# A change to a kernel

A Trainium2 kernel in raw Bass. Each change is traced through the code before it is run; then its result is given, and at the end why.

## The inputs

From the reference program:

~~~python
kernel_name = 'mk_flamingo_gated_d1_seqx_r8_08fc00'
~~~

The reference program's inputs, by name, type and shape:

~~~text
x: float32 [64, 128, 128]
ctx_768: float32 [64, 77, 96]
g_xattn: float32 [1]
g_ffn: float32 [1]
L0_xattn_Wq: float32 [128, 128]
L0_xattn_bq: float32 [128]
L0_xattn_Wk: float32 [96, 128]
L0_xattn_bk: float32 [128]
L0_xattn_Wv: float32 [96, 128]
L0_xattn_bv: float32 [128]
L0_xattn_Wo: float32 [128, 128]
L0_xattn_bo: float32 [128]
L0_ffn_router_w: float32 [32, 128]
L0_ffn_router_bias: float32 [32]
L0_ffn_gate_w: float32 [32, 128, 128]
L0_ffn_up_w: float32 [32, 128, 128]
L0_ffn_down_w: float32 [32, 128, 128]
L0_ffn_sgate_w: float32 [512, 128]
L0_ffn_sup_w: float32 [512, 128]
L0_ffn_sdown_w: float32 [128, 512]
~~~

## The kernel

This version passes the check below. Parts that the changes do not touch are left out, as marked.

~~~python
from contextlib import ExitStack
import concourse.bass as bass
from concourse import mybir
F32 = mybir.dt.float32
BF16 = mybir.dt.bfloat16
U32 = mybir.dt.uint32
I32 = mybir.dt.int32
ALU = mybir.AluOpType
ACT = mybir.ActivationFunctionType
AX_X = mybir.AxisListType.X
B, T, D = 64, 128, 128
NKV, CKV = 77, 96
NH = 16
HD = D // NH
CLAMP = 10000.0
EPS = 1e-5
E, H = 32, 128
TOPK = 4
HS = 512
NS = HS // 128
TOKENS = B * T
CHUNKS = B // 4
EARLY = 1
MID = 11
ROW = D + 2
STRIDE = TOKENS + 128
DUMMY = E * STRIDE
XROWS = DUMMY + 128
TILES = 288
U3 = 18
X_PARTS = (2, 14, 16, 32)
TG = TILES // U3
EAT = 20
TW = EAT + U3 + 6
EHALF = 12
PER = 2
DEEP = 3
UNIT_AT = (1, 5, 9, 13)
PADS_SP = 16
NOWHERE = 1 << 20
C_ID, C_TRI, C_ONE, C_IOTA, C_EOFF, C_T, C_DEST, C_STEP, C_PADD, C_P, C_MASK, C_IND, C_TIND, C_END = (
    0, 128, 256, 384, 416, 448, 469, 473, 477, 478, 479, 483, 491, 499)
W_Q, W_O, W_R, W_SG, W_SU, W_SD, W_END = 0, 128, 256, 288, 800, 1312, 1824
V_RB, V_BO, V_BQ, V_GX, V_GF, V_END = 0, 32, 160, 161, 162, 163
GH = 4
NG = NH // GH
GK = GH * NKV
CH = GK // 128
TAIL = GK - 128 * CH
FILLS = NG * CH // 4 + 1
GC = GH * HD + GH
GS = 4 * GC
def build(nc, x, ctxT, wkv, wts, vecs, consts, gu, dn, out):
    x_rows = nc.dram_tensor("x_rows", (XROWS, ROW), F32).ap()
    y_rows = nc.dram_tensor("y_rows", (TOKENS * TOPK, D), F32).ap()
    tab_dram = nc.dram_tensor("tab_dram", (TG, TW), I32).ap()
    with ExitStack() as stack:
        def sb(name, shape, dt=F32):
            return stack.enter_context(nc.sbuf_tensor(name, shape, dt))
        def sem(name):
            return stack.enter_context(nc.semaphore(name))
        def sems(name, n=2):
            return [sem(f"{name}{i}") for i in range(n)]
        cst = sb("cst", [128, C_END])
# ... lines 65 to 68 left out
        w_t = moe[:, 0:U3 * 2 * H].rearrange("p (u c) -> p u c", u=U3)
        w_dn = sb("w_dn", [128, E * D])
# ... lines 71 to 118 left out
        slotf = sb("slotf", [128, TOPK])
        slot = sb("slot", [128, 2, TOPK], U32)
        dest = sb("dest", [128, 2, TOPK])
        cnt = sb("cnt", [128, E])
# ... lines 123 to 129 left out
        et = sb("et", [128, U3 + 3])
        valid = sb("valid", [128, U3])
        oht = sb("oht", [128, U3, E])
        srow = sb("srow", [128, U3])
        trow = sb("trow", [128, U3])
        row2 = sb("row2", [128, U3])
        tab = sb("tab", [128, TW], I32)
        basei = sb("basei", [1, E], I32)
        tab_sb = sb("tab_sb", [1, TG * TW], I32)
        pad = sb("pad", [128, ROW])
        xin = sb("xin", [128, U3, ROW])
        xT = sb("xT", [128, 2, 128])
        sg = sb("sg", [128, DEEP, H])
        hT = sb("hT", [128, DEEP, 128])
        y_sb = sb("y_sb", [128, U3, D])
        ssg = sb("ssg", [128, 2, 512])
        hs = sb("hs", [128, 2, 512])
        yld = moe[:, :].rearrange("p (s q k d) -> p s q k d", s=4, q=4, k=TOPK)
        ps = stack.enter_context(nc.psum_tensor("ps", [128, 8, 512], F32))
        bank = [ps[:, i, :] for i in range(8)]
        ps_p, ps_o, ps_f, ps_b = bank[4:8]
        ps_xT, ps_gu, ps_dn, ps_g, ps_u, ps_y = bank[0], bank[1:4], bank[4], bank[5], bank[6], bank[7]
        ov = ps[:, 5:7, :].rearrange("p b n -> p (b n)")[:, 0:NG * GS].rearrange("p (g c) -> p g c", c=GS)
        s_cst, s_w, s_vec, s_wkv, s_moe = sem("s_cst"), sem("s_w"), sem("s_vec"), sem("s_wkv"), sem("s_moe")
        s_x = sems("s_x", 4)
        s_zero, s_tg, s_eps, s_bq, s_b2g = (sem(n) for n in ("s_zero", "s_tg", "s_eps", "s_bq", "s_b2g"))
        s_tri, s_base0, s_dest0, s_pad = sem("s_tri"), sem("s_base0"), sem("s_dest0"), sem("s_pad")
        ctx_in, sent = sems("ctx_in"), sems("sent")
        names = ("st1_d mv1_d lv1_d rs1_d xc_d xn_d xnT_p xnT_d kv_p kv_d q_p q_d vt_p vt_d s_p mx_d mxc_d diff_d relu_d "
                 "pt_p pt_d pv_p rden_d on_d oT_p oT_d y_p xb_d x1_d st2_d mv2_d lv2_d rs2_d x2_d x2T_p x2T_d x2Ta_d "
                 "lg_p lg_d top_d ntop_d idx_d idxf_d oh_d pre_p pos_d base_d prod_d slotf_d slot_d e4_d "
                 "rse_d gate_d pidx_d dest_d")
        S = {n: sem(n) for n in names.split()}
        (st1_d, mv1_d, lv1_d, rs1_d, xc_d, xn_d, xnT_p, xnT_d, kv_p, kv_d, q_p, q_d, vt_p, vt_d, s_p, mx_d, mxc_d, diff_d,
         relu_d, pt_p, pt_d, pv_p, rden_d, on_d, oT_p, oT_d, y_p, xb_d, x1_d, st2_d, mv2_d, lv2_d, rs2_d,
         x2_d, x2T_p, x2T_d, x2Ta_d, lg_p, lg_d, top_d, ntop_d, idx_d, idxf_d, oh_d, pre_p, pos_d, base_d, prod_d,
         slotf_d, slot_d, e4_d, rse_d, gate_d, pidx_d, dest_d) = S.values()
        t_step, t_tab, t_store, t_load, t_padded, t_padded2, t_basei = (sem(n) for n in (
            "t_step", "t_tab", "t_store", "t_load", "t_padded", "t_padded2", "t_basei"))
        xin_in, y_sent = sems("xin_in", U3), sems("y_sent", U3)
        xT_p, xT_d, gu_p, sg_d, hT_d, dn_p, y_d = (sems(n, PER) for n in (
            "xT_p", "xT_d", "gu_p", "sg_d", "hT_d", "dn_p", "y_d"))
        yld_in, out_sent = sems("yld_in", 4), sems("out_sent")
        sg_p, ssg_d, hs_d, sy_p, take_d, acc_d = (sem(n) for n in ("sg_p", "ssg_d", "hs_d", "sy_p", "take_d", "acc_d"))
        def need(eng, s, count):
            if not isinstance(count, int) or count > 0:
                eng.wait_ge(s, count)
        passed = sem("passed")
        half_d = sem("half_d")
        def need_first(eng, s, count):
            need(eng, s, count)
            if not isinstance(count, int):
                eng.sem_inc(passed, 1)
        def pipeline(eng, step):
            for i in range(-2, 4):
                step(i, i % 2, lambda k, i=i: 0 <= i + k < B)
            with eng.Fori(1, B // 4 - 1) as j:
                for u in range(4):
                    step(4 * j + u, u % 2, lambda k: True)
            for i in range(B - 4, B + 3):
                step(i, i % 2, lambda k, i=i: 0 <= i + k < B)
        def upto(m, u, each, slots=2):
            return each * ((m - u) // slots) if isinstance(m, int) else each // slots * (m - u)
        def counts(eng, j, last=0, dma=False):
            per_body, each = (1, 32) if dma else (U3 // PER, 1)
            return [None] * dma + [each * (per_body * j + k) if isinstance(j, int) else eng.to_reg(each * (per_body * j + k))
                    for k in range(0 if dma else -1, last + 1)]
        def tile_done(eng, places, n, u):
            need(eng, places[u % len(places)], n[u // len(places) + 2])
        def after(ins, places, n, u):
            count = n[u // len(places) + 2]
            return ins._wait_ge(places[u % len(places)], count)
        def bodies(body, fori):
            body(0, first=True)
            with fori(1, 7) as j:
                body(j, chunk=EARLY - 1)
            body(7)
            with fori(8, 13) as j:
                body(j, chunk=EARLY - 2)
            with fori(13, TG - 1) as j:
                body(j)
            body(TG - 1, last=True)
        def numbers(eng, numbers_sb, at, n, top):
            return nc.values_load_multi_w_load_instructions(
                numbers_sb[0:1, bass.ds(at, n)], engines=[eng.engine], min_val=0, max_val=top,
                skip_runtime_bounds_check_because="the table is computed within its bounds")[1]
        block = stack.enter_context(nc.Block())
        @block.sync
        def _(sp):
            xv = x.rearrange("b t d -> t b d")
            def load_x(q):
                first, n = sum(X_PARTS[:q]), X_PARTS[q]
                sp.dma_start(x_all[:, first * D:(first + n) * D].rearrange("p (b d) -> p b d", d=D),
                             xv[:, first:first + n, :]).then_inc(s_x[q], 16)
            def load_ctx(m, u):
                sp.dma_start(ctx_sb[:, u, :], ctxT[:, bass.ds(m * NKV, NKV)]).then_inc(ctx_in[u], 16)
            load_x(0)
            sp.dma_start(vec[:, :], vecs).then_inc(s_vec, 16)
            sp.dma_start(cst[:, :], consts).then_inc(s_cst, 16)
            sp.dma_start(wkv_sb[:, :], wkv).then_inc(s_wkv, 16)
            load_ctx(0, 0)
            sp.dma_start(w[:, 0:W_SG], wts[:, 0:W_SG]).then_inc(s_w, 16)
            load_ctx(1, 1)
            load_x(1)
            sp.wait_ge(s_pad, 3)
            sp.dma_start(x_rows[DUMMY:DUMMY + 128, :], pad[:, :]).then_inc(t_padded, 16)
            half = E * H
            later = {0: lambda: load_x(2),
                     1: lambda: load_x(3),
                     B - 4: lambda: sp.dma_start(w[:, W_SG:], wts[:, W_SG:]).then_inc(s_moe, 16),
                     B - 3: lambda: sp.dma_start(w_dn[:, :], dn).then_inc(s_moe, 16)}
            def step(i, u, has):
                if has(2) and not (isinstance(i, int) and i < 0):
                    need(sp, kv_p, i + 1)
                    load_ctx(i + 2, u)
                if isinstance(i, int) and i in later:
                    later[i]()
            pipeline(sp, step)
            sp.wait_ge(t_basei, 1)
            def paddings(e):
                for first in numbers(sp, basei, 4 * e, 4, XROWS - 128):
                    sp.dma_start(x_rows[bass.ds(first, 128), :], pad[:, :]).then_inc(t_padded, 16)
            with sp.Fori(0, PADS_SP // 4 - 1) as e:
                paddings(e)
            sp.wait_ge(t_tab, 2)
            sp.dma_start(tab_dram, tab[0:TG, :]).then_inc(t_store, 16)
            paddings(PADS_SP // 4 - 1)
            sp.wait_ge(t_store, 16)
            sp.dma_start(tab_sb[:, :], tab_dram.rearrange("(o n) k -> o (n k)", o=1)).then_inc(t_load, 16)
            sp.wait_ge(t_load, 16)
            sp.wait_ge(t_padded, 16 * (PADS_SP + 1))
            sp.wait_ge(t_padded2, 16 * (E - PADS_SP))
            for u in range(2):
                sp.wait_ge(sent[u], 64 * (B // 2))
            def load_tiles(j, begin=0, end=U3):
                firsts = numbers(sp, tab_sb, j * TW + begin, end - begin, XROWS - 128)
                es = numbers(sp, tab_sb, j * TW + EAT + begin, end - begin + 3, E - 1)
                for u in range(begin, end):
                    need(sp, y_sent[u], 16 * j)
                    sp.dma_start(w_t[:, u, :], gu[:, bass.ds(es[u - begin + 3] * (2 * H), 2 * H)]).then_inc(xin_in[u], 16)
                    sp.dma_start(xin[:, u, :], x_rows[bass.ds(firsts[u - begin], 128), :]).then_inc(xin_in[u], 16)
            load_tiles(0, 0, 4)
            load_tiles(0, 4, U3)
            with sp.Fori(1, TG) as j:
                load_tiles(j)
            for u in range(U3):
                sp.wait_ge(y_sent[u], 16 * TG)
            yv = y_rows.rearrange("(t p k) d -> p t (k d)", p=T, k=TOPK)
            outv = out.rearrange("b t d -> t b d")
            def load_y(c, v):
                if c >= 4:
                    sp.wait_ge(acc_d, c - 3)
                sp.dma_start(yld[:, v, :, :, :].rearrange("p q k d -> p q (k d)"),
                             yv[:, 4 * c:4 * c + 4, :]).then_inc(yld_in[v], 16)
            def store(c, v):
                sp.wait_ge(acc_d, c + 1)
                sp.dma_start(outv[:, 4 * c:4 * c + 4, :],
                             x_all[:, 4 * c * D:4 * (c + 1) * D].rearrange("p (q d) -> p q d", d=D)).then_inc(
                                 out_sent[v], 16)
# ... lines 289 to 291 left out
                store(c, c % 2)
                if c + 4 < CHUNKS:
                    load_y(c + 4, c % 4)
            for v in range(2):
                sp.wait_ge(out_sent[v], 16 * (CHUNKS // 2))
        @block.gpsimd
        def _(pool):
            pool.wait_ge(s_cst, 16)
            nc.gpsimd.tensor_copy(dest[:, 1, :], cst[:, C_DEST:C_DEST + TOPK]).then_inc(s_dest0, 1)
            nc.gpsimd.memset(pad[:, :], 0.0).then_inc(s_pad, 1)
            pool.wait_ge(s_pad, 1)
            nc.gpsimd.tensor_copy(pad[:, D:D + 1].bitcast(U32), cst[:, C_PADD:C_PADD + 1]).then_inc(s_pad, 2)
            pool.wait_ge(s_b2g, 1)
            pool.wait_ge(s_dest0, 1)
            def step(i, u, has):
                o = 1 - u
                if isinstance(i, int) and i in (-2, 0, 3):
                    for q in {-2: (0,), 0: (1,), 3: (2, 3)}[i]:
                        pool.wait_ge(s_x[q], 16)
                if has(0):
                    need_first(pool, xn_d, i + 1)
                    xi = x_all[:, bass.ds(i * D, D)]
                    nc.gpsimd.tensor_tensor(xi, xi, bias2[:, :], ALU.add).then_inc(xb_d, 1)
                if has(2):
                    m = i + 2
                    need(pool, rs1_d, m + 1)
                    need(pool, xnT_p, m - 1)
                    need_first(pool, xn_d, m)
                    nc.gpsimd.tensor_tensor(xc[:, :], x_all[:, bass.ds(m * D, D)],
                                            mv1[:, u, 0:1].broadcast_to([128, D]), ALU.subtract).then_inc(xc_d, 1)
                    need(pool, xc_d, m + 1)
                    nc.gpsimd.tensor_tensor(xn[:, u, :], xc[:, :], rs1[:, u:u + 1].broadcast_to([128, D]),
                                            ALU.mult).then_inc(xn_d, 1)
                if has(-3):
                    m, v = i - 3, o
                    need(pool, pos_d, m + 1)
                    nc.gpsimd.tensor_tensor(prod[:, :, :], onehot[:, :, :],
                                            pos[:, :].unsqueeze(1).broadcast_to([128, TOPK, E]),
                                            ALU.mult).then_inc(prod_d, 1)
                    need(pool, sent[v], upto(m, v, 64))
                    need_first(pool, dest_d, m)
                    nc.gpsimd.tensor_copy(payload[:, v, :, D:D + 1].rearrange("p k o -> p (k o)").bitcast(U32),
                                          dest[:, 1 - v, :]).then_inc(pidx_d, 1)
                    need(pool, pidx_d, m + 1)
                    nc.gpsimd.tensor_tensor(dest[:, v, :], dest[:, 1 - v, :], cst[:, C_STEP:C_STEP + TOPK],
                                            ALU.add).then_inc(dest_d, 1)
                    need_first(pool, slot_d, m + 1)
                    for k in range(TOPK):
                        nc.gpsimd.indirect_dma_start(
                            x_rows, bass.IndirectOffsetOnAxis(ap=slot[:, v, k:k + 1], axis=0),
                            payload[:, v, k, :], None).then_inc(sent[v], 16)
            pipeline(pool, step)
            def scatter(n, u):
                need_first(pool, y_d[u % PER], n[u // PER + 2])
                nc.gpsimd.indirect_dma_start(
                    y_rows, bass.IndirectOffsetOnAxis(ap=xin[:, u, D:D + 1].bitcast(U32), axis=0), y_sb[:, u, :], None,
                    bounds_check=TOKENS * TOPK - 1, oob_is_err=False).then_inc(y_sent[u], 16)
            with pool.Fori(0, TG) as j:
                n = counts(pool, j, U3 // PER)
                for u in range(U3):
                    scatter(n, u)
        @block.scalar
        def _(act):
# ... lines 355 to 361 left out
            def step(i, u, has):
                o = 1 - u
                def relu(n):
                    p = prob[:, u, 2 * n:2 * n + 2, 0:128 * CH]
                    need(act, diff_d, 2 * i + n + 1)
                    nc.scalar.activation(p, p, ACT.Relu, scale=-1.0).then_inc(relu_d, 1)
                def relu_tails():
                    need(act, diff_d, 2 * i)
                    need(act, pt_p, FILLS * (i - 1))
                    nc.scalar.activation(ptail[:, o, :, 0:TAIL], prob[:, o, :, 128 * CH:GK], ACT.Relu,
                                         scale=-1.0).then_inc(relu_d, 1)
                def fill(f):
                    n = 4 if f < FILLS - 1 else NG // 2
                    need(act, pt_p, FILLS * (i - 1) + f + 1)
                    need(act, pv_p, FILLS * (i - 2) + f + 1)
                    nc.scalar.activation(pT[:, f, 0:n, :].rearrange("p a b -> p (a b)"), ps_p[:, 0:n * T], ACT.Exp,
                                         scale=-1.0).then_inc(pt_d, 1)
# ... lines 379 to 433 left out
                if has(-2):
                    need(act, x2T_p, i - 1)
                    need(act, lg_p, i - 2)
                    nc.scalar.copy(x2T[:, :], ps_b[:, 0:T]).then_inc(x2T_d, 1)
                    nc.scalar.copy(x2T_all[:, bass.ds((i - 2) * T, T)], ps_b[:, 0:T]).then_inc(x2Ta_d, 1)
            pipeline(act, step)
            nc.scalar.preload_act_table(ACT.Silu)
            def ssilu(n, u):
                need(act, sg_p, 2 * n + 1)
                need(act, hs_d, n - 1)
                nc.scalar.activation(ssg[:, u % 2, :], bank[u % 2][:, :], ACT.Silu).then_inc(ssg_d, 1)
            act.wait_ge(t_basei, 1)
            for n in range(4 * EARLY):
                for first in numbers(act, basei, PADS_SP + 4 * n, 4, XROWS - 128):
                    act.dma_start(x_rows[bass.ds(first, 128), :], pad[:, :]).then_inc(t_padded2, 16)
                ssilu(n, n % 4)
            def evac(n, u):
                tile_done(act, xT_p, n, u)
                nc.scalar.copy(xT[:, u % 2, :], ps_xT[:, 0:128]).then_inc(xT_d[u % PER], 1)
            def silu(n, u):
                tile_done(act, gu_p, n, u)
                nc.scalar.activation(sg[:, u % DEEP, :], ps_gu[u % DEEP][:, 0:H], ACT.Silu).then_inc(sg_d[u % PER], 1)
            def mixed_silu(c, k):
                unit = 4 * c + k
                need(act, sg_p, 2 * unit + 1)
                need(act, hs_d, unit - 1)
                nc.scalar.activation(ssg[:, k % 2, :], ps_g[:, :], ACT.Silu).then_inc(ssg_d, 1)
            def body(j, first=False, last=False, chunk=None):
                n = counts(act, j, U3 // PER + 1)
                for u in range(U3):
                    silu(n, u)
                    if not (last and u >= U3 - 2):
                        evac(n, u + 2)
                    if chunk is not None and u in UNIT_AT:
                        mixed_silu(j + chunk, UNIT_AT.index(u))
            for u in range(2):
                evac(counts(act, 0, 1), u)
            bodies(body, act.Fori)
            with act.Fori(EARLY + MID, CHUNKS) as j:
                for u in range(4):
                    ssilu(4 * j + u, u)
        @block.vector
        def _(dve):
            nc.vector.memset(ptail[:, :, :, :], 0.0).then_inc(s_zero, 1)
# ... lines 478 to 480 left out
            dve.wait_ge(s_cst, 16)
            nc.vector.tensor_copy(tri[:, :], cst[:, C_TRI:C_TRI + 128]).then_inc(s_tri, 1)
            nc.vector.tensor_copy(ones[:, :], cst[:, C_ONE:C_ONE + 128]).then_inc(s_tri, 1)
            nc.vector.tensor_copy(base[:, 0, :], cst[:, C_EOFF:C_EOFF + E]).then_inc(s_base0, 1)
            dve.wait_ge(s_zero, 2)
            for n in range(2):
                for g in range(NG):
                    nc.vector.tensor_copy(vt[:, n, :, g, GH * HD:GC],
                                          cst[:, C_IND:C_IND + CH * GH].rearrange("p (c a) -> p c a", c=CH))
                for g in range(NG // 2):
                    r = nc.vector.tensor_copy(vtail[:, n, g, :, GH * HD:GC],
# ... lines 492 to 494 left out
            dve.wait_ge(s_tg, 1)
            nc.vector.tensor_scalar(bias2[:, :], vec[:, V_BO:V_BO + D], tg[:, 0:1], None, ALU.mult).then_inc(s_b2g, 1)
            dve.wait_ge(s_base0, 1)
            mask = cst[:, C_MASK:C_MASK + GH].unsqueeze(1).unsqueeze(3).broadcast_to([128, 2, GH, NKV])
            def step(i, u, has):
# ... lines 500 to 508 left out
                if has(2):
                    m = i + 2
                    nc.vector.bn_stats(st1[:, u, :], x_all[:, bass.ds(m * D, D)]).then_inc(st1_d, 1)
                if has(-2):
                    need(dve, rden_d, i - 1)
# ... lines 514 to 523 left out
                def maxima(n):
                    need(dve, s_p, 2 * i + n + 1)
                    nc.vector.reduce_max(mx[:, 2 * GH * n:2 * GH * (n + 1)].rearrange("p (g a) -> p g a", a=GH),
                                         ps[:, 2 * n:2 * n + 2, 0:GK].rearrange("p g (a k) -> p g a k", k=NKV),
                                         AX_X).then_inc(mx_d, 1)
# ... lines 529 to 541 left out
                if has(-3):
# ... lines 543 to 546 left out
                    need(dve, top_d, m + 1)
                    nc.vector.tensor_scalar(ntop[:, :], top[:, 0:1], -1.0, None, ALU.mult).then_inc(ntop_d, 1)
                    nc.vector.max_index(idx[:, :], top[:, :], lg[:, :]).then_inc(idx_d, 1)
                if has(0):
# ... lines 551 to 565 left out
                def difference(n):
                    nc.vector.scalar_tensor_tensor(
                        out=prob[:, u, 2 * n:2 * n + 2, :].rearrange("p g (a k) -> p g a k", a=GH),
                        in0=ps[:, 2 * n:2 * n + 2, 0:GK].rearrange("p g (a k) -> p g a k", k=NKV), scalar=-CLAMP,
                        in1=mxc[:, 2 * GH * n:2 * GH * (n + 1)].rearrange("p (g a) -> p g a", a=GH).unsqueeze(
                            3).broadcast_to([128, 2, GH, NKV]),
                        op0=ALU.max, op1=ALU.subtract).then_inc(diff_d, 1)
# ... lines 573 to 615 left out
            def shared_hidden(n, u):
                need(dve, ssg_d, n + 1)
                need(dve, sg_p, 2 * n + 2)
                need(dve, sy_p, 4 * (n - 1))
                nc.vector.tensor_tensor(hs[:, u % 2, :], ssg[:, u % 2, :], bank[2 + u % 2][:, :],
                                        ALU.mult).then_inc(hs_d, 1)
            def take(c):
                for q in range(4):
                    xq = x_all[:, bass.ds((4 * c + q) * D, D)]
                    need(dve, sy_p, 16 * c + 12 + q + 1)
                    nc.vector.scalar_tensor_tensor(out=xq, in0=bank[4 + q][:, 0:D], scalar=tg[:, 1:2], in1=xq,
                                                   op0=ALU.mult, op1=ALU.add).then_inc(take_d, 1)
            steps = [0]
            def link(ins):
                steps[0] += 1
                ins.then_inc(t_step, 1)
                dve.wait_ge(t_step, steps[0])
# ... lines 633 to 646 left out
            wide = [128, U3 + 3, E]
            link(nc.vector.tensor_tensor(past[:, :, :], tnum.unsqueeze(2).broadcast_to(wide),
                                         ends[:, :].unsqueeze(1).broadcast_to(wide), ALU.is_ge))
            link(nc.vector.reduce_sum(et[:, :], past[:, :, :], AX_X))
            nc.vector.tensor_scalar(tab[:, EAT:EAT + U3 + 3], et[:, :], float(E - 1), None, ALU.min).then_inc(t_tab, 1)
            shared_hidden(0, 0)
            half = [128, U3, E]
            link(nc.vector.tensor_scalar(valid[:, :], et[:, 3:], float(E), None, ALU.is_lt))
            link(nc.vector.tensor_tensor(oht[:, :, :], iota.unsqueeze(1).broadcast_to(half),
                                         et[:, 3:].unsqueeze(2).broadcast_to(half), ALU.is_equal))
            link(nc.vector.tensor_tensor(past[:, 0:U3, :], oht[:, :, :],
                                         adj[:, :].unsqueeze(1).broadcast_to(half), ALU.mult))
            link(nc.vector.reduce_sum(srow[:, :], past[:, 0:U3, :], AX_X))
            link(nc.vector.tensor_scalar(trow[:, :], tnum[:, 3:], 128.0, float(-DUMMY), ALU.mult, ALU.add))
            link(nc.vector.tensor_tensor(row2[:, :], trow[:, :], valid[:, :], ALU.mult))
            link(nc.vector.tensor_tensor(trow[:, :], row2[:, :], srow[:, :], ALU.add))
            nc.vector.tensor_scalar(tab[:, 0:U3], trow[:, :], float(DUMMY), None, ALU.add).then_inc(t_tab, 1)
            for n in range(1, 4 * EARLY):
                shared_hidden(n, n % 4)
                if n % 4 == 0:
                    take(n // 4 - 1)
            take(EARLY - 1)
            def hidden(n, u):
                tile_done(dve, sg_d, n, u)
                nc.vector.tensor_tensor(hT[:, u % DEEP, :], sg[:, u % DEEP, :], ps_gu[u % DEEP][:, H:2 * H],
                                        ALU.mult).then_inc(hT_d[u % PER], 1)
            def result(n, u):
                tile_done(dve, dn_p, n, u)
                nc.vector.tensor_scalar(y_sb[:, u % U3, :], ps_dn[:, 0:D], xin[:, u % U3, D + 1:ROW], None,
                                        ALU.mult).then_inc(y_d[u % PER], 1)
            def mixed_hidden(c, k):
                unit = 4 * c + k
                need(dve, ssg_d, unit + 1)
                need(dve, sg_p, 2 * unit + 2)
                need(dve, sy_p, 4 * (unit - 1))
                nc.vector.tensor_tensor(hs[:, k % 2, :], ssg[:, k % 2, :], ps_u[:, :], ALU.mult).then_inc(hs_d, 1)
            def mixed_take(c):
                xs = x_all[:, bass.ds(c * 4 * D, 4 * D)]
                need(dve, sy_p, 16 * c + 16)
                nc.vector.scalar_tensor_tensor(out=xs, in0=ps_y[:, :], scalar=tg[:, 1:2], in1=xs,
                                               op0=ALU.mult, op1=ALU.add).then_inc(take_d, 4)
            def body(j, first=False, last=False, chunk=None):
                n = counts(dve, j, U3 // PER)
                for u in range(U3):
                    if not (first and u < 3):
                        result(n, u - 3)
                    hidden(n, u)
                    if chunk is not None and u - 1 in UNIT_AT:
                        mixed_hidden(j + chunk, UNIT_AT.index(u - 1))
                if chunk is not None:
                    mixed_take(j + chunk)
            bodies(body, dve.Fori)
            for u in range(3):
                result(counts(dve, TG), u - 3)
            def combine(c):
                dve.wait_ge(yld_in[c % 4], 16 * (c // 4 + 1))
                dve.wait_ge(take_d, 4 * (c + 1))
                xs = x_all[:, 4 * c * D:4 * (c + 1) * D].rearrange("p (q d) -> p q d", d=D)
                two, one = yld[:, c % 4, :, 0:2, :], yld[:, c % 4, :, 0, :]
                nc.vector.tensor_tensor(two, two, yld[:, c % 4, :, 2:4, :], ALU.add).then_inc(half_d, 1)
                dve.wait_ge(half_d, 2 * c + 1)
                nc.vector.tensor_tensor(one, one, yld[:, c % 4, :, 1, :], ALU.add).then_inc(half_d, 1)
                dve.wait_ge(half_d, 2 * c + 2)
                nc.vector.tensor_tensor(xs, xs, one, ALU.add).then_inc(acc_d, 1)
            late = EARLY + MID
            ready = 0
            for n in range(4 * late, B):
                shared_hidden(n, n % 4)
                if n % 4 == 0 and n > 4 * late:
                    take(n // 4 - 1)
                if n >= 4 * late + 4 and ready < n // 4:
                    combine(ready)
                    ready += 1
# ... lines 720 to 723 left out
        def _(pe):
# ... lines 725 to 730 left out
            def step(i, u, has):
# ... lines 732 to 765 left out
                def keys_values():
                    if has(1):
                        m = i + 1
                        need(pe, ctx_in[o], upto(m, o, 16) + 16)
                        need(pe, vt_d, m)
                        for n in range(2):
                            r = nc.tensor.matmul(ps_f[:, n * NKV:(n + 1) * NKV], wkv_sb[:, n * D:(n + 1) * D], ctx_sb[:, o, :],
                                                 start=True, stop=True)
                        r.then_inc(kv_p, 1)
# ... lines 775 to 785 left out
                if has(-3):
                    need(pe, x2_d, i - 2)
                    need(pe, base_d, i - 3)
                    nc.tensor.transpose(ps_b[:, 0:T], payload[:, o, 0, 0:D], ident).then_inc(x2T_p, 1)
                keys_values()
                if has(-1):
                    turn(0)
                if has(-3):
                    need(pe, x2Ta_d, i - 2)
                    nc.tensor.matmul(ps_b[:, 0:E], x2T[:, :], w[:, W_R:W_R + E], start=True,
                                     stop=True).then_inc(lg_p, 1)
                if has(1):
                    need(pe, kv_d, i + 2)
                    need(pe, xn_d, i + 2)
                    nc.tensor.transpose(ps_f[:, 0:T], xn[:, o, :], ident).then_inc(xnT_p, 1)
                if has(-2):
                    need(pe, on_d, i - 1)
                    need(pe, lg_d, i - 2)
                    nc.tensor.transpose(ps_b[:, 0:T], o_sb[:, :], ident).then_inc(oT_p, 1)
                if has(-1):
                    turn(1)
                if has(1):
                    need(pe, xnT_d, i + 2)
                    nc.tensor.matmul(ps_f[:, 0:T], w[:, W_Q:W_Q + D], xnT[:, o, :], start=True,
                                     stop=True).then_inc(q_p, 1)
                if has(-2):
                    need(pe, oT_d, i - 1)
                    nc.tensor.matmul(ps_b[:, 0:D], oT[:, :], w[:, W_O:W_O + D], start=True, stop=True).then_inc(y_p, 1)
                if has(-1):
                    context(0)
# ... lines 816 to 840 left out
            def shared_up(c, n, u):
                need(pe, ssg_d, n - 1)
                need(pe, hs_d, n - 1)
                for which, (at, bk) in enumerate(((W_SG, u % 2), (W_SU, 2 + u % 2))):
                    nc.tensor.matmul(bank[bk][:, :], w[:, at + 128 * u:at + 128 * (u + 1)],
                                     x2T_all[:, bass.ds(c * 512, 512)], start=True, stop=True).then_inc(sg_p, 1)
            def shared_down(n, u):
                need(pe, hs_d, n + 1)
                for q in range(4):
                    if u == 0:
                        need(pe, take_d, n - 4 + q + 1)
                    nc.tensor.matmul(bank[4 + q][:, 0:D], hs[:, u % 2, q * 128:(q + 1) * 128],
                                     w[:, W_SD + 128 * u:W_SD + 128 * (u + 1)], start=u == 0,
                                     stop=u == NS - 1).then_inc(sy_p, 1)
# ... lines 855 to 857 left out
            shared_up(0, 0, 0)
            for n in range(1, 4 * EARLY):
                shared_up(n // 4, n, n % 4)
                shared_down(n - 1, (n - 1) % 4)
            shared_down(4 * EARLY - 1, 3)
            pe.wait_ge(take_d, 4 * EARLY)
            pe.wait_ge(t_load, 16)
            def turn_x(n16, n, u):
                if u > 0:
                    tile_done(pe, xT_d, n, u - 1)
                after(nc.tensor.transpose(ps_xT[:, 0:128], xin[:, u % U3, 0:D], ident),
                      xin_in, n16, u).then_inc(xT_p[u % PER], 1)
            def gate_up(n, u):
                after(nc.tensor.matmul(ps_gu[u % DEEP][:, 0:H], w_t[:, u % U3, 0:H], xT[:, u % 2, :],
                                       start=True, stop=True), xT_d, n, u)
                nc.tensor.matmul(ps_gu[u % DEEP][:, H:2 * H], w_t[:, u % U3, H:2 * H], xT[:, u % 2, :],
                                 start=True, stop=True).then_inc(gu_p[u % PER], 1)
            def down(n, u, e):
                tile_done(pe, y_d, n, u - 1)
                after(nc.tensor.matmul(ps_dn[:, 0:D], hT[:, u % DEEP, :], w_dn[:, bass.ds(e * D, D)], start=True,
                                       stop=True), hT_d, n, u).then_inc(dn_p[u % PER], 1)
            def units(c, k):
                unit = 4 * c + k
                return unit if isinstance(unit, int) else pe.to_reg(unit)
            def mixed_gate(c, k):
                unit = units(c, k)
                nc.tensor.matmul(ps_g[:, :], w[:, W_SG + 128 * k:W_SG + 128 * (k + 1)],
                                 x2T_all[:, bass.ds(c * 512, 512)], start=True,
                                 stop=True)._wait_ge(ssg_d, unit).then_inc(sg_p, 1)
            def mixed_up(c, k):
                unit = units(c, k)
                nc.tensor.matmul(ps_u[:, :], w[:, W_SU + 128 * k:W_SU + 128 * (k + 1)],
                                 x2T_all[:, bass.ds(c * 512, 512)], start=True,
                                 stop=True)._wait_ge(hs_d, unit).then_inc(sg_p, 1)
            def mixed_down(c, k):
                unit = 4 * c + k
                need(pe, hs_d, unit + 1)
                if k == 0:
                    need(pe, take_d, unit)
                for q in range(4):
                    nc.tensor.matmul(ps_y[:, q * D:(q + 1) * D], hs[:, k % 2, q * 128:(q + 1) * 128],
                                     w[:, W_SD + 128 * k:W_SD + 128 * (k + 1)], start=k == 0 and q == 0,
                                     stop=k == NS - 1 and q == 3).then_inc(sy_p, 1)
            def body(j, first=False, last=False, chunk=None):
                es = numbers(pe, tab_sb, j * TW + EAT, EHALF, E - 1)
                n, n16 = counts(pe, j, U3 // PER + 1), counts(pe, j, 2, dma=True)
                for u in range(U3):
                    if not (first and u < 3):
                        down(n, u - 3, es[u])
                    gate_up(n, u)
                    if chunk is not None and u in UNIT_AT:
                        mixed_gate(j + chunk, UNIT_AT.index(u))
                    if chunk is not None and u - 1 in UNIT_AT:
                        mixed_up(j + chunk, UNIT_AT.index(u - 1))
                    if not (last and u >= U3 - 2):
                        turn_x(n16, n, u + 2)
                    if chunk is not None and u - 3 in UNIT_AT:
                        mixed_down(j + chunk, UNIT_AT.index(u - 3))
                    if u == EHALF - 3:
                        es = es + numbers(pe, tab_sb, j * TW + EAT + EHALF, U3 + 3 - EHALF, E - 1)
                if last:
                    n = counts(pe, j, U3 // PER)
                    for u in range(U3 - 3, U3):
                        down(n, u, es[u + 3])
            for u in range(2):
                turn_x(counts(pe, 0, 1, dma=True), counts(pe, 0, 1), u)
            bodies(body, pe.Fori)
            for u in range(PER):
                pe.wait_ge(y_d[u], TILES // PER)
            pe.wait_ge(take_d, 4 * (EARLY + MID))
            first = 4 * (EARLY + MID)
            shared_up(EARLY + MID, first, 0)
            for n in range(first + 1, B):
                shared_up(n // 4, n, n % 4)
                shared_down(n - 1, (n - 1) % 4)
            shared_down(B - 1, 3)
def kernel(**inp):
    import numpy as np
    import concourse.bacc as bacc
    from concourse.bass_utils import run_bass_kernel_spmd as run
    def arr(name):
        return np.asarray(inp[name])
    def rep(v):
        return np.broadcast_to(v, (128, v.size))
    p = np.arange(128)
    f = np.float32
# ... lines 944 to 978 left out
    aps = [nc.dram_tensor(f"in_{k}", v.shape, mybir.dt.from_np(v.dtype), kind="ExternalInput").ap()
           for k, v in ins.items()]
    out = nc.dram_tensor("out", (B, T, D), F32, kind="ExternalOutput").ap()
# ... lines 982 to 985 left out
~~~

## The check

Each version is built for the chip and then run in the instruction-level simulator with its race detector on. The run must end, and the outputs must be finite and agree with the reference within bounds. A version can fail by a data race, a semaphore race, a deadlock, NaN or inf, wrong values, a read of memory that it has not written, or a refusal by the build. The simulator fills memory that was never written with NaN and refuses most reads of bytes that still belong to an earlier tile.

## Change 1, to the kernel above

~~~diff
--- before.py
+++ after.py
@@ -21,7 +21,7 @@
 TOKENS = B * T
 CHUNKS = B // 4
 EARLY = 1
-MID = 11
+MID = 10
 ROW = D + 2
 STRIDE = TOKENS + 128
 DUMMY = E * STRIDE
@@ -136,7 +136,7 @@
         tab = sb("tab", [128, TW], I32)
         basei = sb("basei", [1, E], I32)
         tab_sb = sb("tab_sb", [1, TG * TW], I32)
-        pad = sb("pad", [128, ROW])
+        pad = sb("pad", [128, 8, ROW])
         xin = sb("xin", [128, U3, ROW])
         xT = sb("xT", [128, 2, 128])
         sg = sb("sg", [128, DEEP, H])
@@ -148,7 +148,7 @@
         ps = stack.enter_context(nc.psum_tensor("ps", [128, 8, 512], F32))
         bank = [ps[:, i, :] for i in range(8)]
         ps_p, ps_o, ps_f, ps_b = bank[4:8]
-        ps_xT, ps_gu, ps_dn, ps_g, ps_u, ps_y = bank[0], bank[1:4], bank[4], bank[5], bank[6], bank[7]
+        ps_xT, ps_gu, ps_dn, ps_g, ps_u, ps_y = bank[0], bank[1:3], bank[3:5], bank[5], bank[6], bank[7]
         ov = ps[:, 5:7, :].rearrange("p b n -> p (b n)")[:, 0:NG * GS].rearrange("p (g c) -> p g c", c=GS)
         s_cst, s_w, s_vec, s_wkv, s_moe = sem("s_cst"), sem("s_w"), sem("s_vec"), sem("s_wkv"), sem("s_moe")
         s_x = sems("s_x", 4)
@@ -192,27 +192,28 @@
             return each * ((m - u) // slots) if isinstance(m, int) else each // slots * (m - u)
         def counts(eng, j, last=0, dma=False):
             per_body, each = (1, 32) if dma else (U3 // PER, 1)
-            return [None] * dma + [each * (per_body * j + k) if isinstance(j, int) else eng.to_reg(each * (per_body * j + k))
-                    for k in range(0 if dma else -1, last + 1)]
+            return [None] * (2 * dma) + [each * (per_body * j + k) if isinstance(j, int) else eng.to_reg(each * (per_body * j + k))
+                    for k in range(0 if dma else -2, last + 1)]
         def tile_done(eng, places, n, u):
-            need(eng, places[u % len(places)], n[u // len(places) + 2])
+            need(eng, places[u % len(places)], n[u // len(places) + 3])
         def after(ins, places, n, u):
-            count = n[u // len(places) + 2]
+            count = n[u // len(places) + 3]
             return ins._wait_ge(places[u % len(places)], count)
         def bodies(body, fori):
             body(0, first=True)
-            with fori(1, 7) as j:
-                body(j, chunk=EARLY - 1)
-            body(7)
-            with fori(8, 13) as j:
-                body(j, chunk=EARLY - 2)
-            with fori(13, TG - 1) as j:
-                body(j)
+            with fori(0, (TG - 4) // 3) as t:
+                body(3 * t + 1, chunk=EARLY + 2 * t)
+                body(3 * t + 2, chunk=EARLY + 2 * t + 1)
+                body(3 * t + 3)
+            with fori(TG - 3, TG - 1) as j:
+                body(j, chunk=EARLY + MID + 1 - TG + j)
             body(TG - 1, last=True)
         def numbers(eng, numbers_sb, at, n, top):
             return nc.values_load_multi_w_load_instructions(
                 numbers_sb[0:1, bass.ds(at, n)], engines=[eng.engine], min_val=0, max_val=top,
                 skip_runtime_bounds_check_because="the table is computed within its bounds")[1]
+        def padding(first):
+            return x_rows[bass.ds(first, 128), :].rearrange("(p r) d -> p (r d)", r=8)
         block = stack.enter_context(nc.Block())
         @block.sync
         def _(sp):
@@ -232,7 +233,7 @@
             load_ctx(1, 1)
             load_x(1)
             sp.wait_ge(s_pad, 3)
-            sp.dma_start(x_rows[DUMMY:DUMMY + 128, :], pad[:, :]).then_inc(t_padded, 16)
+            sp.dma_start(x_rows[DUMMY:DUMMY + 128, :], pad[:, 0, :]).then_inc(t_padded, 16)
             half = E * H
             later = {0: lambda: load_x(2),
                      1: lambda: load_x(3),
@@ -248,14 +249,9 @@
             sp.wait_ge(t_basei, 1)
             def paddings(e):
                 for first in numbers(sp, basei, 4 * e, 4, XROWS - 128):
-                    sp.dma_start(x_rows[bass.ds(first, 128), :], pad[:, :]).then_inc(t_padded, 16)
-            with sp.Fori(0, PADS_SP // 4 - 1) as e:
+                    sp.dma_start(padding(first), pad[0:16, :, :].rearrange("p r d -> p (r d)")).then_inc(t_padded, 16)
+            with sp.Fori(0, PADS_SP // 4) as e:
                 paddings(e)
-            sp.wait_ge(t_tab, 2)
-            sp.dma_start(tab_dram, tab[0:TG, :]).then_inc(t_store, 16)
-            paddings(PADS_SP // 4 - 1)
-            sp.wait_ge(t_store, 16)
-            sp.dma_start(tab_sb[:, :], tab_dram.rearrange("(o n) k -> o (n k)", o=1)).then_inc(t_load, 16)
             sp.wait_ge(t_load, 16)
             sp.wait_ge(t_padded, 16 * (PADS_SP + 1))
             sp.wait_ge(t_padded2, 16 * (E - PADS_SP))
@@ -298,9 +294,10 @@
         def _(pool):
             pool.wait_ge(s_cst, 16)
             nc.gpsimd.tensor_copy(dest[:, 1, :], cst[:, C_DEST:C_DEST + TOPK]).then_inc(s_dest0, 1)
-            nc.gpsimd.memset(pad[:, :], 0.0).then_inc(s_pad, 1)
+            nc.gpsimd.memset(pad[:, :, :], 0.0).then_inc(s_pad, 1)
             pool.wait_ge(s_pad, 1)
-            nc.gpsimd.tensor_copy(pad[:, D:D + 1].bitcast(U32), cst[:, C_PADD:C_PADD + 1]).then_inc(s_pad, 2)
+            nc.gpsimd.tensor_copy(pad[:, :, D:D + 1].rearrange("p r o -> p (r o)").bitcast(U32),
+                                  cst[:, C_PADD:C_PADD + 1].broadcast_to([128, 8])).then_inc(s_pad, 2)
             pool.wait_ge(s_b2g, 1)
             pool.wait_ge(s_dest0, 1)
             def step(i, u, has):
@@ -341,8 +338,12 @@
                             x_rows, bass.IndirectOffsetOnAxis(ap=slot[:, v, k:k + 1], axis=0),
                             payload[:, v, k, :], None).then_inc(sent[v], 16)
             pipeline(pool, step)
+            pool.wait_ge(t_tab, 2)
+            pool.dma_start(tab_dram, tab[0:TG, :]).then_inc(t_store, 16)
+            pool.wait_ge(t_store, 16)
+            pool.dma_start(tab_sb[:, :], tab_dram.rearrange("(o n) k -> o (n k)", o=1)).then_inc(t_load, 16)
             def scatter(n, u):
-                need_first(pool, y_d[u % PER], n[u // PER + 2])
+                need_first(pool, y_d[u % PER], n[u // PER + 3])
                 nc.gpsimd.indirect_dma_start(
                     y_rows, bass.IndirectOffsetOnAxis(ap=xin[:, u, D:D + 1].bitcast(U32), axis=0), y_sb[:, u, :], None,
                     bounds_check=TOKENS * TOPK - 1, oob_is_err=False).then_inc(y_sent[u], 16)
@@ -445,14 +446,14 @@
             act.wait_ge(t_basei, 1)
             for n in range(4 * EARLY):
                 for first in numbers(act, basei, PADS_SP + 4 * n, 4, XROWS - 128):
-                    act.dma_start(x_rows[bass.ds(first, 128), :], pad[:, :]).then_inc(t_padded2, 16)
+                    act.dma_start(padding(first), pad[0:16, :, :].rearrange("p r d -> p (r d)")).then_inc(t_padded2, 16)
                 ssilu(n, n % 4)
             def evac(n, u):
                 tile_done(act, xT_p, n, u)
                 nc.scalar.copy(xT[:, u % 2, :], ps_xT[:, 0:128]).then_inc(xT_d[u % PER], 1)
             def silu(n, u):
                 tile_done(act, gu_p, n, u)
-                nc.scalar.activation(sg[:, u % DEEP, :], ps_gu[u % DEEP][:, 0:H], ACT.Silu).then_inc(sg_d[u % PER], 1)
+                nc.scalar.activation(sg[:, u % DEEP, :], ps_gu[u % 2][:, 0:H], ACT.Silu).then_inc(sg_d[u % PER], 1)
             def mixed_silu(c, k):
                 unit = 4 * c + k
                 need(act, sg_p, 2 * unit + 1)
@@ -465,7 +466,7 @@
                     if not (last and u >= U3 - 2):
                         evac(n, u + 2)
                     if chunk is not None and u in UNIT_AT:
-                        mixed_silu(j + chunk, UNIT_AT.index(u))
+                        mixed_silu(chunk, UNIT_AT.index(u))
             for u in range(2):
                 evac(counts(act, 0, 1), u)
             bodies(body, act.Fori)
@@ -668,11 +669,11 @@
             take(EARLY - 1)
             def hidden(n, u):
                 tile_done(dve, sg_d, n, u)
-                nc.vector.tensor_tensor(hT[:, u % DEEP, :], sg[:, u % DEEP, :], ps_gu[u % DEEP][:, H:2 * H],
+                nc.vector.tensor_tensor(hT[:, u % DEEP, :], sg[:, u % DEEP, :], ps_gu[u % 2][:, H:2 * H],
                                         ALU.mult).then_inc(hT_d[u % PER], 1)
             def result(n, u):
                 tile_done(dve, dn_p, n, u)
-                nc.vector.tensor_scalar(y_sb[:, u % U3, :], ps_dn[:, 0:D], xin[:, u % U3, D + 1:ROW], None,
+                nc.vector.tensor_scalar(y_sb[:, u % U3, :], ps_dn[u % 2][:, 0:D], xin[:, u % U3, D + 1:ROW], None,
                                         ALU.mult).then_inc(y_d[u % PER], 1)
             def mixed_hidden(c, k):
                 unit = 4 * c + k
@@ -692,9 +693,9 @@
                         result(n, u - 3)
                     hidden(n, u)
                     if chunk is not None and u - 1 in UNIT_AT:
-                        mixed_hidden(j + chunk, UNIT_AT.index(u - 1))
+                        mixed_hidden(chunk, UNIT_AT.index(u - 1))
                 if chunk is not None:
-                    mixed_take(j + chunk)
+                    mixed_take(chunk)
             bodies(body, dve.Fori)
             for u in range(3):
                 result(counts(dve, TG), u - 3)
@@ -867,14 +868,16 @@
                     tile_done(pe, xT_d, n, u - 1)
                 after(nc.tensor.transpose(ps_xT[:, 0:128], xin[:, u % U3, 0:D], ident),
                       xin_in, n16, u).then_inc(xT_p[u % PER], 1)
-            def gate_up(n, u):
-                after(nc.tensor.matmul(ps_gu[u % DEEP][:, 0:H], w_t[:, u % U3, 0:H], xT[:, u % 2, :],
+            def gate_up(n, u, first=False):
+                if not (first and u < 2):
+                    tile_done(pe, hT_d, n, u - 2)
+                after(nc.tensor.matmul(ps_gu[u % 2][:, 0:H], w_t[:, u % U3, 0:H], xT[:, u % 2, :],
                                        start=True, stop=True), xT_d, n, u)
-                nc.tensor.matmul(ps_gu[u % DEEP][:, H:2 * H], w_t[:, u % U3, H:2 * H], xT[:, u % 2, :],
+                nc.tensor.matmul(ps_gu[u % 2][:, H:2 * H], w_t[:, u % U3, H:2 * H], xT[:, u % 2, :],
                                  start=True, stop=True).then_inc(gu_p[u % PER], 1)
             def down(n, u, e):
-                tile_done(pe, y_d, n, u - 1)
-                after(nc.tensor.matmul(ps_dn[:, 0:D], hT[:, u % DEEP, :], w_dn[:, bass.ds(e * D, D)], start=True,
+                tile_done(pe, y_d, n, u - 2)
+                after(nc.tensor.matmul(ps_dn[u % 2][:, 0:D], hT[:, u % DEEP, :], w_dn[:, bass.ds(e * D, D)], start=True,
                                        stop=True), hT_d, n, u).then_inc(dn_p[u % PER], 1)
             def units(c, k):
                 unit = 4 * c + k
@@ -899,26 +902,27 @@
                                      w[:, W_SD + 128 * k:W_SD + 128 * (k + 1)], start=k == 0 and q == 0,
                                      stop=k == NS - 1 and q == 3).then_inc(sy_p, 1)
             def body(j, first=False, last=False, chunk=None):
-                es = numbers(pe, tab_sb, j * TW + EAT, EHALF, E - 1)
+                es = es0 if first else numbers(pe, tab_sb, j * TW + EAT, EHALF, E - 1)
                 n, n16 = counts(pe, j, U3 // PER + 1), counts(pe, j, 2, dma=True)
                 for u in range(U3):
                     if not (first and u < 3):
                         down(n, u - 3, es[u])
-                    gate_up(n, u)
+                    gate_up(n, u, first)
                     if chunk is not None and u in UNIT_AT:
-                        mixed_gate(j + chunk, UNIT_AT.index(u))
+                        mixed_gate(chunk, UNIT_AT.index(u))
                     if chunk is not None and u - 1 in UNIT_AT:
-                        mixed_up(j + chunk, UNIT_AT.index(u - 1))
+                        mixed_up(chunk, UNIT_AT.index(u - 1))
                     if not (last and u >= U3 - 2):
                         turn_x(n16, n, u + 2)
                     if chunk is not None and u - 3 in UNIT_AT:
-                        mixed_down(j + chunk, UNIT_AT.index(u - 3))
+                        mixed_down(chunk, UNIT_AT.index(u - 3))
                     if u == EHALF - 3:
                         es = es + numbers(pe, tab_sb, j * TW + EAT + EHALF, U3 + 3 - EHALF, E - 1)
                 if last:
                     n = counts(pe, j, U3 // PER)
                     for u in range(U3 - 3, U3):
                         down(n, u, es[u + 3])
+            es0 = numbers(pe, tab_sb, EAT, EHALF, E - 1)
             for u in range(2):
                 turn_x(counts(pe, 0, 1, dma=True), counts(pe, 0, 1), u)
             bodies(body, pe.Fori)
~~~

### Trace

1. The hunks, in order.
- `MID` 11→10.
- `pad` becomes `[128, 8, ROW]`.
- `ps_gu` shrinks to banks 1-2, and `ps_dn` becomes banks 3-4.
- `counts`, `tile_done` and `after` shift their list origin by one.
- `bodies` gets a new loop split with explicit chunks, and `padding(first)` is new.
- SP: the dummy row uses `pad[:, 0, :]`, the paddings use 16 partitions, and the table DMAs leave.
- Pool: larger memset and copy of `pad`, the two table DMAs arrive, and the `scatter` index shifts.
- ACT: padding shape, bank in `silu`, chunk argument.
- DVE: banks in `hidden` and `result`, chunk argument.
- PE: `gate_up` waits on `hT_d`, `down` waits on `y_d` two tiles back, `es0` is new, chunk argument.

2. Index shift. The non-DMA list now starts at k=-2, so index 3 means k=1, as index 2 did before. For `places` of length 2 and u=0 the count is 9j+1, as before. For DMA the list is `[None, None, k=0, k=1, k=2]`. Index 3 is k=1, or 32(j+1), and u+2=18 gives index 4, k=2.
Upper ends: PE and ACT bodies hold k up to 10, so index 12; `turn_x` at 19 asks for tile 18 and needs 18//2+3=12. DVE and Pool hold index 11; tile 17 needs 8+3=11. `counts(pe, 0, 1)` has four entries, and `turn_x` at u=1 uses index 3. `counts(dve, TG)` has indices 0..2, and results -3..-1 use 1, 2, 2. All are in range.

3. Lower end. `down(n, u - 3, ...)` at u=0 calls `tile_done(pe, y_d, n, u - 2)` with -5. The place is (-5)%2=1, the index -3+3=0, the count 9j-2. Tile -5 is tile 13 of the previous body, its seventh odd tile, so 9(j-1)+7 = 9j-2. That agrees.
Could a negative register be used? Pool runs j from 0 and forms 9·0-2, but `scatter` reads only index 3 and up. The k=-1 entry was already negative there. On the other engines, dynamic j is at least 1, so the smallest is 7.

4. Loop cover. `TG` = 288//18 = 16. `fori(0, 4)` gives bodies 1..12, the second loop 13 and 14, then 15 with `last`; body 0 comes first. Chunks: t=0 gives 1, 2; t=3 gives 7, 8; j=13 gives 1+10+1-16+13=9; j=14 gives 10. That is chunks 1..10, ten of them, equal to `MID`. Bodies 3, 6, 9, 12 carry none.
`mixed_gate` for chunk 1, k=0 waits `ssg_d` >= 4, which the four early units supply. `mixed_down` at k=0 waits `take_d` >= 4c; each chunk adds 4 through `mixed_take`. Skipping a body changes none of these totals.

5. Late part. PE waits `take_d` >= 44 and starts unit 44; ACT runs `Fori(11, 16)`; DVE runs n from 44. `take(11)` comes at n=48. `combine` starts at n=48 with c=0 and reaches c=14 at n=62, where `take_d` must be 60; `take(14)` was issued at n=60. `yld_in[c % 4]` is fed by `load_y`, whose fourth-later load waits `acc_d` at c-3, met by the earlier combine. The loop's tail (lines 720-723) is left out, so whether it finishes from `ready` cannot be read.

6. Two gate/up banks. `gate_up(u)` writes bank 1+u%2, last read by `silu(u-2)` and `hidden(u-2)`. Does something order both reads? `tile_done(pe, hT_d, n, u - 2)` waits for `hidden`, which itself waited `sg_d` of that tile, so both reads are over. At j, u=0 the count is 9j on the even semaphore, meaning tile 16 of the previous body. At j=0, u=2 the count is 1. The first two tiles skip the wait; their banks were last used by early shared units, and PE passed `take_d` >= 4, which follows `hs_d` = 4. No PSUM collision between two engines results; the Trainium skill's PSUM page makes that a same-bank, same-quadrant matter.

7. Two down banks. Tile t uses bank 3+t%2; negative u keeps parity because 18 is even, and `result` uses the same expression. `down(t)` waits `y_d` of t-2, the last reader of its bank. At j=0, tiles 0 and 1 skip (count 0): bank 3 was last read by shared unit 3, covered by `hs_d` 4, and bank 4 by `take`, covered by `take_d` 4. After the bodies, the wait `y_d[u]` >= 144 covers banks 3 and 4 before `shared_up` and `shared_down` reuse them.

8. Rings that leaned on the older, tighter wait. Could `hidden(u)` overwrite `hT[u % 3]` while `down(u-3)` reads? DVE issues `result(u - 3)` first, which waits `dn_p` of u-3. Could `silu(u)` overwrite `sg[u % 3]` before `hidden(u-3)` is done? `silu(u)` waits `gu_p(u)`, and `gate_up(u)` follows `down(u-3)`, which waited `hT_d(u-3)`; the new wait is later still. `xT[u % 2]`: `evac(u+2)` waits the transpose issued behind `gate_up(u)`, and the skill's TensorE page says matmuls complete in program order. `y_sb`, `xin` and `w_t` stay behind `y_sent`.

9. Deadlock. PE at step u needs `hT_d(u-2)`. DVE reaches `hidden(u-2)` after `result(u-5)`, whose `down` PE issued at step u-2. ACT reaches `silu(u-2)` after `evac(u-1)`, whose transpose PE issued at step u-3. With a unit at u=5: `mixed_hidden` blocks DVE after `hidden(6)`, needing `mixed_up`, which PE issues at step 6 after `gate_up(6)`; that needs only `hT_d(4)`. `mixed_take` needs `mixed_down` at PE step 16, which needs `hs_d` from DVE step 14. No cycle.

10. Padding. `(p r) d -> p (r d)` with r=8 turns 128 rows into [16, 1040]; `pad[0:16]` flattens to [16, 1040]. The row holds zeros and, at column D of each of 8 rows, the `C_PADD` value; the copy's output and broadcast input are both [128, 8], SBUF only, legal on GpSimd. The rows now come from partitions 0..15, so per-partition values would repeat; the constant's contents are in the left-out lines, though `NOWHERE` = 1<<20 exceeds the bound `TOKENS * TOPK - 1` = 32767 and suggests one skipped destination.
SP waits `s_pad` >= 3, the total of 1+2. Counts: 1+16 on `t_padded`, 16 on `t_padded2`, both as waited for. ACT's read follows `t_basei`, reached only after Pool's last `prod_d` increment, which sits behind the copy on every core.

11. Table DMAs on Pool. `t_tab` >= 2 means both DVE table writes are done; the store is I32 to I32; the load waits `t_store` >= 16. SP and PE wait `t_load` >= 16. DVE reaches the second `t_tab` after `shared_hidden(0, 0)`, needing PE and ACT, which at that point need nothing from Pool after its pipeline. Columns 18, 19 and 41..43 of `tab` travel too; their first write, if any, is left out and the DMA's range is unchanged.

12. `es0`. It reads `tab_sb` at `EAT`, the same as j=0, after PE's `t_load` wait and before `bodies`. `es + numbers(...)` makes a new list.
Register use grows by one count per body, and one loop now holds three bodies. No register limit is printed. `pad` grows by 3640 bytes per partition; the total cannot be formed.

13. No fault found. The riskiest new access is the write of a two-bank `ps_gu`, closed by `tile_done(pe, hT_d, n, u - 2)`. What remains open is space and registers at build. The forecast is a pass.

Verdict before the run: it passes the check (chance of passing: 86 in 100).

### Result

The version passed the check. It also gave the right result on a Trainium2 chip.

## Why change 1 passed

A near version deadlocked:

~~~text
DeadlockException: Deadlock detected!
simulate(): machine quiescent with 15 timeline(s) still parked — deadlock:
  Core 0: PE waits for DVE, DVE waits for PE.
  The program has branches, so an instruction said to be still to come may never run.
  Core 0: PE is stuck at I-8174 (FusedRegOps, just before kernel.py:880): y_d1 (Sem233) is 7 and mus
~~~

From that version to this one:

~~~diff
--- before.py
+++ after.py
@@ -193,10 +193,10 @@
         def counts(eng, j, last=0, dma=False):
             per_body, each = (1, 32) if dma else (U3 // PER, 1)
-            return [None] * dma + [each * (per_body * j + k) if isinstance(j, int) else eng.to_reg(each * (per_body * j + k))
-                    for k in range(0 if dma else -1, last + 1)]
+            return [None] * (2 * dma) + [each * (per_body * j + k) if isinstance(j, int) else eng.to_reg(each * (per_body * j + k))
+                    for k in range(0 if dma else -2, last + 1)]
         def tile_done(eng, places, n, u):
-            need(eng, places[u % len(places)], n[u // len(places) + 2])
+            need(eng, places[u % len(places)], n[u // len(places) + 3])
         def after(ins, places, n, u):
-            count = n[u // len(places) + 2]
+            count = n[u // len(places) + 3]
             return ins._wait_ge(places[u % len(places)], count)
         def bodies(body, fori):
@@ -344,5 +344,5 @@
             pool.dma_start(tab_sb[:, :], tab_dram.rearrange("(o n) k -> o (n k)", o=1)).then_inc(t_load, 16)
             def scatter(n, u):
-                need_first(pool, y_d[u % PER], n[u // PER + 2])
+                need_first(pool, y_d[u % PER], n[u // PER + 3])
                 nc.gpsimd.indirect_dma_start(
                     y_rows, bass.IndirectOffsetOnAxis(ap=xin[:, u, D:D + 1].bitcast(U32), axis=0), y_sb[:, u, :], None,
~~~

The most delicate place is the new `tile_done(pe, y_d, n, u - 2)` in `down`. A body opens with `down(n, u - 3, es[u])` at u=0, so the tile asked for is -5. Python gives -5 % 2 = 1 and -5 // 2 = -3. With `+ 3` and a list that starts at k=-2, that is index 0, count 9j-2. Tile 13 of the previous body is its seventh odd tile, so the count is exact: 7 at j=1.

The near version kept `range(0 if dma else -1, last + 1)` and `+ 2`. The same tile then gives index -1, which Python takes from the end of the list. The PE list ends at k=10, so the wait becomes 9j+10, or 19 at j=1. Body 0 skips u < 3, so body 1 meets it first. The message fits: PE is stuck with `y_d1` at 7, the very value that should have sufficed. The required number is cut off, so 19 comes from the code. PE cannot issue the matmul whose `dn_p` DVE needs, hence PE and DVE wait on each other.

The old one-back wait reached only tile -4, index 0, so `+ 2` was safe there. The rule comes from the code and Python indexing.

The trace in hindsight. The forecast was right. Step 3 decided it: it put tile -5 at index 0, count 9j-2, exactly where the near version wraps to the end of the list. Step 2 recounts correctly at the upper ends. No conclusion is false, but step 9's "that needs only `hT_d(4)`" is too narrow: `gate_up(6)` also waits `xT_d` of tile 6 and `mixed_up` waits `hs_d` of the unit before, both raised by earlier steps, so there is still no cycle.

The pass settles the open build doubts of step 12, space and registers, and the tail loop of step 5. Step 10 rested on left-out lines for what precedes `t_basei` and on a guess about the `C_PADD` constant. Step 11 left the first write of `tab` columns 18, 19 and 41 to 43 open. The chip run gave the right result too.

To carry over. When a wait is moved further back in a ring whose counts sit in a Python list, compute the index for the most negative tile: below zero it silently picks an entry from the list's end.
